# Vector-engine residue step of the transposed MLP input, with per-unit activation buffers laid over the spent MoE weights

A Trainium2 kernel in raw Bass, reviewed for correctness before it was run.

## The reference

~~~python
import numpy as np
import jax
import jax.numpy as jnp
def _softmax(x, axis=-1):
    return jax.nn.softmax(x, axis=axis)
def _gelu(x):
    return jax.nn.gelu(x, approximate=True)
def _silu(x):
    return jax.nn.silu(x)
def _sigmoid(x):
    return jax.nn.sigmoid(x)
def _layernorm(x, axis=-1, eps=1e-05):
    m = jnp.mean(x, axis=axis, keepdims=True)
    v = jnp.var(x, axis=axis, keepdims=True)
    return (x - m) / jnp.sqrt(v + eps)
def _scatter_add(tgt, idx, src, axis=0):
    return tgt.at[idx].add(src)
def _segment_sum(src, seg, n):
    return jax.ops.segment_sum(src, seg, n)
kernel_name = 'mk_flamingo_gated_d2_seqx_r8_8a3694'
def setup_inputs(seed: int=0):
    np.random.seed(seed)
    _w = jnp.asarray
    def _rec_inputs():
        import jax
        import jax.numpy as jnp
        _rk = jax.random.key(seed)
        x = 0.0003765 + 1 * jax.random.normal(jax.random.fold_in(_rk, 1), (8, 128, 256), jnp.float32)
        _lenS = 128 - jax.random.randint(jax.random.fold_in(_rk, 7), (8,), 0, max(1, 128 // 4) + 1, jnp.int32)
        _lenS2 = 128 - jax.random.randint(jax.random.fold_in(_rk, 8), (8,), 0, max(1, 128 // 4) + 1, jnp.int32)
        _ctx_2048P = jax.random.normal(jax.random.fold_in(_rk, 11), (8, 16, 256), jnp.float32)
        _ctx_2048c = jax.random.dirichlet(jax.random.fold_in(_rk, 511), 0.3 * jnp.ones((16,), jnp.float32), (8, 128))
        _ctx_2048t = jnp.einsum('bsk,bkd->bsd', _ctx_2048c, _ctx_2048P)
        _ctx_2048t = _ctx_2048t * jax.lax.rsqrt(jnp.mean(jnp.square(_ctx_2048t)) + 1e-12) * 0.953939
        ctx_2048 = -0.000292821 + 1.00034 * (_ctx_2048t + 0.3 * jax.random.normal(jax.random.fold_in(_rk, 611), (8, 128, 256), jnp.float32))
        _validS = jnp.arange(128)[None, :] < _lenS[:, None]
        _validS2 = jnp.arange(128)[None, :] < _lenS2[:, None]
        _causal = jnp.tril(jnp.ones((128, 128), dtype=bool))
        mask_BxS2_bk0 = jnp.logical_not(jnp.broadcast_to(_validS2[:, :], (8, 128)))
        _g = jax.random.normal(jax.random.fold_in(_rk, 9001), (2, 2), jnp.float32)
        _g = jnp.sign(_g) * jnp.maximum(jnp.abs(_g), 1.0) + (_g == 0) * 1.0
        g_xattn = _g[0]
        g_ffn = _g[1]
        return (x, ctx_2048, mask_BxS2_bk0, g_xattn, g_ffn)
    x, ctx_2048, mask_BxS2_bk0, g_xattn, g_ffn = _rec_inputs()
    def _L0_xattn_setup():
        import jax, jax.numpy as jnp
        import numpy as np
        key = jax.random.key(seed)
        k1, k2, k3, k4, k5 = jax.random.split(key, 5)
        B, D_MODEL, L = (2, 128, 256)
        HEAD_DIM = 8
        H = D_MODEL // HEAD_DIM
        return {'k': jax.random.normal(k1, (B, D_MODEL, L), dtype=jnp.float32), 'v': jax.random.normal(k2, (B, D_MODEL, L), dtype=jnp.float32), 'q': jax.random.normal(k3, (B, D_MODEL, L), dtype=jnp.float32), 'ssm_kernel': jax.random.normal(k4, (H, L), dtype=jnp.float32), 'D': jax.random.normal(k5, (H,), dtype=jnp.float32), 'head_dim': HEAD_DIM}
    _L0_xattn_all = _L0_xattn_setup()
    _L0_xattn_in = {k: v for k, v in _L0_xattn_all.items() if k in ('ssm_kernel', 'D')}
    del _L0_xattn_all
    def _L0_ffn_setup():
        import jax, jax.numpy as jnp
        import numpy as np
        TOP_K = 8
        NEG_INF = -1000000000.0
        key = jax.random.key(seed)
        ks = jax.random.split(key, 6)
        B, S, H, I, E, G, GS = (1, 256, 256, 176, 64, 8, 8)
        sc = 0.02
        return {'hidden_states': jax.random.normal(ks[0], (B, S, H), jnp.float32), 'gate_w': jax.random.normal(ks[1], (E, H), jnp.float32) * sc, 'mask_up_w': jax.random.normal(ks[2], (G, H, GS), jnp.float32) * sc, 'gate_proj_w': jax.random.normal(ks[3], (G, I, H), jnp.float32) * sc, 'up_proj_w': jax.random.normal(ks[4], (G, I, H), jnp.float32) * sc, 'down_proj_w': jax.random.normal(ks[5], (G, H, I), jnp.float32) * sc, 'inv_map': jnp.arange(G * GS, dtype=jnp.int64).reshape(G, GS)}
    _L0_ffn_all = _L0_ffn_setup()
    _L0_ffn_in = {k: v for k, v in _L0_ffn_all.items() if k in ('gate_w', 'mask_up_w', 'gate_proj_w', 'up_proj_w', 'down_proj_w', 'inv_map')}
    del _L0_ffn_all
    def _L1_xattn_setup():
        import jax, jax.numpy as jnp
        import numpy as np
        key = jax.random.key(seed)
        k1, k2, k3 = jax.random.split(key, 3)
        B, S, D, M = (8, 256, 256, 128)
        hidden_states = jax.random.normal(k1, (B, S, D), dtype=jnp.float32)
        memory_tokens = jax.random.normal(k2, (B, M, D), dtype=jnp.float32)
        memory_mask = jax.random.randint(k3, (B, M), 0, 2).astype(jnp.bool_)
        return {'hidden_states': hidden_states, 'memory_tokens': memory_tokens, 'memory_mask': memory_mask}
    _L1_xattn_all = _L1_xattn_setup()
    _L1_xattn_in = {k: v for k, v in _L1_xattn_all.items() if k in ()}
    del _L1_xattn_all
    def _L1_ffn_setup():
        import jax, jax.numpy as jnp
        import numpy as np
        B, S, D, H = (8, 512, 256, 640)
        def ternarize_weight(w):
            abs_mean = jnp.maximum(jnp.mean(jnp.abs(w)), 1e-05)
            thr = 0.7 * abs_mean
            one = jnp.ones((), dtype=w.dtype)
            q = jnp.where(w > thr, one, jnp.where(w < -thr, -one, jnp.zeros((), dtype=w.dtype)))
            return w + jax.lax.stop_gradient(q * abs_mean - w)
        key = jax.random.key(seed)
        k1, k2, k3 = jax.random.split(key, 3)
        x = jax.random.normal(k1, (B, S, D), dtype=jnp.float32)
        w_fc = jax.random.normal(k2, (H, D), dtype=jnp.float32) / np.sqrt(D).astype(np.float32)
        w_proj = jax.random.normal(k3, (D, H), dtype=jnp.float32) / np.sqrt(H).astype(np.float32)
        return {'x': x, 'w_fc': w_fc, 'w_proj': w_proj}
    _L1_ffn_all = _L1_ffn_setup()
    _L1_ffn_in = {k: v for k, v in _L1_ffn_all.items() if k in ('w_fc', 'w_proj')}
    del _L1_ffn_all
    return {'x': x, 'ctx_2048': ctx_2048, 'mask_BxS2_bk0': mask_BxS2_bk0, 'g_xattn': g_xattn, 'g_ffn': g_ffn, 'L0_xattn_ssm_kernel': _L0_xattn_in['ssm_kernel'], 'L0_xattn_D': _L0_xattn_in['D'], 'L0_ffn_gate_w': _L0_ffn_in['gate_w'], 'L0_ffn_mask_up_w': _L0_ffn_in['mask_up_w'], 'L0_ffn_gate_proj_w': _L0_ffn_in['gate_proj_w'], 'L0_ffn_up_proj_w': _L0_ffn_in['up_proj_w'], 'L0_ffn_down_proj_w': _L0_ffn_in['down_proj_w'], 'L0_ffn_inv_map': _L0_ffn_in['inv_map'], 'L1_ffn_w_fc': _L1_ffn_in['w_fc'], 'L1_ffn_w_proj': _L1_ffn_in['w_proj']}
def reference(x, ctx_2048, mask_BxS2_bk0, g_xattn, g_ffn, L0_xattn_ssm_kernel, L0_xattn_D, L0_ffn_gate_w, L0_ffn_mask_up_w, L0_ffn_gate_proj_w, L0_ffn_up_proj_w, L0_ffn_down_proj_w, L0_ffn_inv_map, L1_ffn_w_fc, L1_ffn_w_proj):
    import jax
    import jax.numpy as jnp
    def _L0_xattn_ref(k, v, q, ssm_kernel, D, head_dim):
        import jax, jax.numpy as jnp
        import numpy as np
        B, HD, L = k.shape
        H = HD // head_dim
        fft_size = 2 * L
        k_ = k.reshape(B, H, head_dim, L)
        v_ = v.reshape(B, H, head_dim, L)
        q_ = q.reshape(B, H, head_dim, L)
        kv = jnp.einsum('bhil,bhjl->bijhl', k_, v_)
        kv_f = jnp.fft.rfft(kv, n=fft_size)
        kernel_f = jnp.fft.rfft(ssm_kernel, n=fft_size)
        y = jnp.fft.irfft(kv_f * kernel_f, n=fft_size)[..., :L]
        out = y + kv * D[None, None, None, :, None]
        out = jnp.einsum('bijhl,bhil->bjhl', out, q_)
        out = jnp.transpose(out, (0, 2, 1, 3)).reshape(B, H * head_dim, L)
        return out.astype(k.dtype)
    def _L0_ffn_ref(hidden_states, gate_w, mask_up_w, gate_proj_w, up_proj_w, down_proj_w, inv_map):
        import jax, jax.numpy as jnp
        import numpy as np
        TOP_K = 8
        NEG_INF = -1000000000.0
        B, S, H = hidden_states.shape
        x = hidden_states.reshape(-1, H)
        N = x.shape[0]
        E = gate_w.shape[0]
        scores = jax.nn.softmax(x @ gate_w.T, axis=-1)
        topk_w, topk_idx = jax.lax.top_k(scores, TOP_K)
        w_e = jnp.zeros((N, E), x.dtype).at[jnp.arange(N)[:, None], topk_idx].add(topk_w)
        flat = w_e[:, inv_map]
        scalar = flat.sum(-1)
        soft = jax.nn.softmax(jnp.where(flat == 0, NEG_INF, flat), axis=-1)
        xg = x[:, None, :] + jnp.einsum('ngi,ghi->ngh', soft, mask_up_w)
        g = jnp.einsum('ngh,gih->ngi', xg, gate_proj_w)
        u = jnp.einsum('ngh,gih->ngi', xg, up_proj_w)
        a = jax.nn.silu(g) * u
        d = jnp.einsum('ngi,ghi->ngh', a, down_proj_w)
        y = jnp.einsum('ng,ngh->nh', scalar, d)
        return y.reshape(B, S, H)
    def _L1_xattn_ref(hidden_states, memory_tokens, memory_mask):
        import jax, jax.numpy as jnp
        import numpy as np
        B, S, D = hidden_states.shape
        scale = 1.0 / jnp.sqrt(jnp.asarray(D, hidden_states.dtype))
        scores = jnp.einsum('bsd,bmd->bsm', hidden_states, memory_tokens) * scale
        neg_inf = jnp.asarray(-1e+30, scores.dtype)
        scores = jnp.where(memory_mask[:, None, :], scores, neg_inf)
        attn = jax.nn.softmax(scores, axis=-1)
        readout = jnp.einsum('bsm,bmd->bsd', attn, memory_tokens)
        valid_b = jnp.any(memory_mask, axis=-1)
        out = jnp.where(valid_b[:, None, None], readout, jnp.zeros_like(readout))
        return out
    def _L1_ffn_ref(x, w_fc, w_proj):
        import jax, jax.numpy as jnp
        import numpy as np
        B, S, D, H = (8, 512, 256, 640)
        def ternarize_weight(w):
            abs_mean = jnp.maximum(jnp.mean(jnp.abs(w)), 1e-05)
            thr = 0.7 * abs_mean
            one = jnp.ones((), dtype=w.dtype)
            q = jnp.where(w > thr, one, jnp.where(w < -thr, -one, jnp.zeros((), dtype=w.dtype)))
            return w + jax.lax.stop_gradient(q * abs_mean - w)
        h = jnp.einsum('bsd,hd->bsh', x, ternarize_weight(w_fc))
        h = jnp.square(jax.nn.relu(h))
        return jnp.einsum('bsh,dh->bsd', h, ternarize_weight(w_proj))
    x = x + jnp.tanh(g_xattn[0]) * _L0_xattn_ref(ctx_2048, ctx_2048, _layernorm(x, axis=-1), L0_xattn_ssm_kernel, L0_xattn_D, 8)
    x = x + jnp.tanh(g_ffn[0]) * _L0_ffn_ref(_layernorm(x, axis=-1), L0_ffn_gate_w, L0_ffn_mask_up_w, L0_ffn_gate_proj_w, L0_ffn_up_proj_w, L0_ffn_down_proj_w, L0_ffn_inv_map)
    x = x + jnp.tanh(g_xattn[1]) * _L1_xattn_ref(_layernorm(x, axis=-1), ctx_2048, mask_BxS2_bk0)
    x = x + jnp.tanh(g_ffn[1]) * _L1_ffn_ref(_layernorm(x, axis=-1), L1_ffn_w_fc, L1_ffn_w_proj)
    return x
_drawn_inputs = setup_inputs
def setup_inputs(seed=0):
    import zlib
    import numpy as np
    out = dict(_drawn_inputs(seed))
    spreads = {'g_ffn': (-1.0, 0.6)}
    factors = {'L0_ffn_gate_w': 8.0,
     'L0_ffn_mask_up_w': 8.0,
     'L0_ffn_gate_proj_w': 8.0,
     'L0_ffn_up_proj_w': 8.0,
     'L0_ffn_down_proj_w': 8.0,
     'L1_ffn_w_fc': 7.661,
     'L1_ffn_w_proj': 6.833}
    for name, (base, spread) in spreads.items():
        noise = np.random.default_rng([zlib.crc32(name.encode()), seed]).standard_normal(out[name].shape)
        drawn = base * np.exp(spread * noise) if base else spread * noise
        out[name] = jnp.asarray(drawn.astype(out[name].dtype))
    for name, factor in factors.items():
        out[name] = (out[name] * factor).astype(out[name].dtype)
    return out
~~~

## The kernel before

This version read memory that it had not written, or went out of bounds:

~~~text
RuntimeError: Attempt to read data for sbuf tensor x1t_late0_89 (id: 46) accessed memory that's potentially conflicting with
  - w_split_52 (line 265, 
~~~

Parts that the change does not touch are left out, as marked.

~~~python
import numpy as np
import concourse.bass as bass
from concourse import mybir
F32, F32R, I32, U8 = mybir.dt.float32, mybir.dt.float32r, mybir.dt.int32, mybir.dt.uint8
ALU, ACT, AXX = mybir.AluOpType, mybir.ActivationFunctionType, mybir.AxisListType.X
P = 128
B, L = 8, 256
HEADS, HD = 16, 8
Q = 4
RQ = 2
RUNITS = B // RQ
NE, NG, GS = 64, 8, 8
NI = 176
GI = NG * NI
TILES = GI // P
CW = 2 * NI
NCH = GI // CW
NJ = 640
JT = NJ // P
TAPS = 5
YW = TAPS * HD
NKV = 3
KV_BY_DVE = [(0, 0)]
NPROD = 4
EXT = HD + TAPS - 1
ROWS = HD + 1
KPAD = 384
EPS = 1e-5
PART_TILES = [range(0, 4), range(4, 8), range(8, 11)]
NPART = len(PART_TILES)
WORDS = {"gate": 0, "up": 1}
TERNARY = ["fc", "proj"]
TOE_LOADS = [range(0, 2), range(2, 4), range(4, 8), range(8, 12), range(12, 16)]
UNITS = [range(0, 2), range(2, 4), range(4, 6), range(6, 7), range(7, 8)]
LATE_UNIT = 3
RING_LOADS = ["gate0", "gate1", "gate2", "up0", "up1", "up2", "down0", "down1"]
RING_LAST = {"gate0": ("turn_w", "gate", 1), "gate1": ("turn_w", "gate", 3), "gate2": ("turn_w", "gate", 5),
             "up0": ("turn_w", "up", 1), "up1": ("turn_w", "up", 3), "up2": ("turn_w", "up", 5),
             "down0": ("turn_down", 5), "down1": ("turn_down", 5)}
WARMS = [12, 0, 0]
KEEPS = [2, 1, 4, 2, 3, 1]
TIMES = {
# ... lines 43 to 172 left out
SCHEDULE = make_schedule()
# ... lines 174 to 232 left out
USES = plan_psum()
NORMS = [s[1:] for s in SCHEDULE if s[0] == "stat"]
# ... lines 235 to 253 left out
HIDDEN = [(u, j) for _, u, j in (s for s in SCHEDULE if s[0] == "hidden")]
def build(nc, x, ctx_rows, mask, g_xattn, g_ffn, kernel_rev, skip, gate_w, mask_up_w, gate_p, up_p, down_p, inv_map,
# ... lines 256 to 307 left out
    lag_rows = nc.dram_tensor("lag_rows", (HEADS, KPAD), F32).ap()
# ... lines 309 to 319 left out
    hid_of = [hid_t, hid_t, hid_t] + hid_late
    x1t_of = [x1t, x1t, x1t] + x1t_late
    qt = sb("qt", [P, 2, 2 * P])
    neg = sb("neg", [P, B * P])
# ... lines 324 to 369 left out
    banks = [nc.alloc_psum_tensor(f"bank{k}", [P, 512], F32) for k in range(8)]
    filled = [nc.alloc_semaphore(f"filled{k}") for k in range(8)]
    drained = [nc.alloc_semaphore(f"drained{k}") for k in range(8)]
# ... lines 373 to 466 left out
    with block:
# ... lines 468 to 518 left out
        SMALL = 16 * 4
        @block.tensor
        def _(pe):
# ... lines 522 to 531 left out
            for step in SCHEDULE:
# ... lines 533 to 740 left out
                elif kind == "hidden":
# ... lines 742 to 747 left out
                    for part in range(2):
                        wait_drained(pe, ("turn_1", u), part + 1)
                        for i, j in enumerate(range(2 * jp, min(2 * jp + 2, JT))):
                            for kt in range(2):
                                last = pe.matmul(psum(step)[:, i * n:(i + 1) * n],
                                                 fc_t[:, kt, j * P:(j + 1) * P], x1t_of[u][:, part, kt, 0:n],
                                                 start=part + i + kt == 0,
                                                 stop=part + kt == 2 and 2 * jp + i == min(2 * jp + 1, JT - 1))
# ... lines 756 to 772 left out
        def _(act_e):
# ... lines 774 to 781 left out
            for step in SCHEDULE:
# ... lines 783 to 886 left out
                elif kind == "turn_1":
# ... lines 888 to 891 left out
                    n = P * len(UNITS[u])
                    drain(copy(x1t_of[u][:, 0, :, 0:n], psum(step)[:, 0:2 * n].rearrange("p (t n) -> p t n", t=2)), step)
                elif kind == "top":
                    r = step[1]
# ... lines 896 to 941 left out
                elif kind == "hidden":
                    _, u, jp = step
                    n = HIDDEN.index((u, jp))
                    rows = P * len(UNITS[u])
                    j0, nj = 2 * jp, min(2, JT - 2 * jp)
                    wait_filled(act_e, step)
                    if n == 0:
                        wait_filled(act_e, ("flat", RUNITS - 1))
                        act_e.wait_ge(soft_made, RUNITS)
                    if n >= 2:
                        act_e.wait_ge(hid_sq, n - 1)
                    drain(act_e.activation(relu[:, n % 2, 0:nj * rows], psum(step)[:, 0:nj * rows], ACT.Relu), step)
                    wait_drained(act_e, step)
                    if jp == 0:
                        wait_filled(act_e, ("up", B - 1, NPART - 1) if u >= LATE_UNIT else ("out", u - 1) if u else
                                    ("turn_proj", 2))
                    act_e.activation(hid_of[u][:, j0:j0 + nj, 0, 0:rows], relu[:, n % 2, 0:nj * rows].rearrange(
                        "p (j c) -> p j c", c=rows), ACT.Square).then_inc(hid_hi, 1)
        @block.vector
        def _(dve):
            own = [0]
            def mine(ins):
                own[0] += 1
                ins.then_inc(dve_own, 1)
                dve.wait_ge(dve_own, own[0])
            def residue(dst, key, src, hi, reads=1):
                wait_drained(dve, key, reads)
                drain(dve.tensor_tensor(dst, src, hi.bitcast(F32), ALU.subtract), key)
            dve.wait_ge(consts_made, 4)
            mine(dve.tensor_scalar(pidx[:, 1:2], pidx[:, 0:1], 3, 3, ALU.logical_shift_right, ALU.bitwise_and))
            mine(dve.tensor_copy(pidx_f[:, :], pidx[:, :]))
            for g in range(4):
                last = dve.tensor_scalar(ind[:, 0, g:g + 1], pidx_f[:, 1:2], float(g), None, ALU.is_equal)
            last.then_inc(ind_made, 1)
            pairs = [t[:, :].rearrange("p (n k c) -> p n k c", n=2, c=32) for t in (mix_mat, ident)]
            dve.tensor_tensor(pairs[0], pairs[1][:, :, ::-1, :], pairs[1], ALU.subtract).then_inc(mix_made, 1)
            for step in SCHEDULE:
                kind = step[0]
                if kind == "onehot":
                    dve.wait_ge(small_loaded, SMALL)
                    mine(dve.tensor_scalar(inv_i[:, :], inv_i[:, :], NE - 1, NE - 1, ALU.bitwise_and, ALU.bitwise_and))
                    mine(dve.tensor_copy(inv_f[:, :], inv_i[:, :]))
                    dve.tensor_scalar(onehot[:, :], inv_f[:, :], pidx_f[0:NE, 0:1], None, ALU.is_equal).then_inc(onehot_made, 1)
                elif kind == "mu_lo":
                    dve.wait_ge(mu4_made, 2)
                    dve.tensor_tensor(mu_blocks(0, 1), mu_wide, mu_blocks(0, 0).bitcast(F32), ALU.subtract).then_inc(mu4_made, 1)
                elif kind == "stat":
                    _, which, k = step
                    n = NORMS.index((which, k))
                    rows = batches_of(which, k)
                    updates_of_x(dve, which, k)
                    if n >= 2 and scaled_late(NORMS[n - 2][0]):
                        dve.wait_ge(rstd_done, n - 1)
                    if n >= 2 and by_scalar(*NORMS[n - 2]):
                        dve.wait_ge(shift_made, scalar_norms(n - 1))
                    for i, b in enumerate(rows):
                        if n == 0 and i == 2:
                            dve.wait_ge(x_loaded[0], 16)
                        last = dve.bn_stats(stats[:, n % 2, i, :], x_res[:, b, :])
                    mine(last)
                    for i in range(len(rows)):
                        last = dve.bn_aggr(mv[:, n % 2, i, :], stats[:, n % 2, i, :])
                    if by_scalar(which, k):
                        last.then_inc(stats_done, 1)
                        dve.wait_ge(stats_done, n + 1)
                        dve.tensor_scalar(shift[:, 0, n % 2, 0:len(rows)], mv[:, n % 2, 0:len(rows), 0], -1.0, None,
                                          ALU.mult).then_inc(mean_turned, 1)
                        continue
                    last.then_inc(stats_done, 1)
                elif kind == "norm" and not by_scalar(*step[1:]):
                    _, which, k = step
                    n = NORMS.index((which, k))
                    if scaled_late(which):
                        dve.wait_ge(stats_done, n + 1)
                    else:
                        dve.wait_ge(rstd_done, n + 1)
                    if which == "mix" and k:
                        turned(dve, "mix", 0)
                    elif which == "moe":
                        turned(dve, "mix", 1)
                        if k >= Q // RQ:
                            wait_filled(dve, ("turn_soft", k - Q // RQ))
                    elif which in ("cross", "mlp"):
                        before = [m for m in NORMS[:n] if m[0] in ("cross", "mlp")]
                        if before:
                            turned(dve, *before[-1])
                    if scaled_late(which):
                        for i, b in enumerate(batches_of(which, k)):
                            dve.tensor_scalar(xn1[:, i, :], x_res[:, b, :], mv[:, n % 2, i, 0:1], None,
                                              ALU.subtract).then_inc(normed, 1)
                        continue
                    for i, b in enumerate(batches_of(which, k)):
                        to, rows = xn[:, b % Q, :], x_res[:, b, :]
                        if which == "mix":
                            to = to.rearrange("p (t l) -> p t l", t=2)[:, :, ::-1]
                            rows = rows.rearrange("p (t l) -> p t l", t=2)
                        dve.tensor_scalar(to, rows, mv[:, n % 2, i, 0:1], rstd[:, n % 2, i:i + 1], ALU.subtract,
                                          ALU.mult).then_inc(normed, 1)
                elif step == ("turn_q", 0, 1):
                    wait_filled(dve, step)
                    for dst, src in extended(step):
                        drain(dve.tensor_copy(dst, src), step)
                elif kind == "conv":
                    _, half, h = step
                    if h == 0:
                        for t in range(2):
                            wait_drained(dve, ("turn_q", half, t))
                    hn = half * HEADS + h
                    if hn >= NPROD:
                        dve.wait_ge(folded, (hn - NPROD) // 2 + 1)
                    else:
                        dve.wait_ge(prod_cleared, 1)
                    wait_filled(dve, step)
                    y = psum(step)
                    qb = h * 2 * Q * EXT
                    o = prod[:, hn % NPROD]
                    drain(dve.tensor_tensor(o[:, :, 0:TAPS, 0:HD], view(y, 0, [[YW, 2 * Q], [HD, TAPS], [1, HD]]),
                                            view(q_ext, qb, [[EXT, 2 * Q], [1, TAPS], [1, HD]]), ALU.mult), step)
                    shifted_rows = view(prod, ((hn % NPROD) * 2 * Q * ROWS + TAPS) * HD + 1,
                                        [[ROWS * HD, 2 * Q], [HD + 1, 3], [1, HD]])
                    drain(dve.tensor_tensor(shifted_rows, view(y, HD, [[YW, 2 * Q], [HD, 3], [1, HD]]),
                                            view(q_ext, qb, [[EXT, 2 * Q], [0, 3], [1, HD]]), ALU.mult), step)
                elif kind == "kv" and step[1:] in KV_BY_DVE:
                    _, half, g = step
                    for t in range(2):
                        wait_drained(dve, ("turn_ctx", half, t))
                    make_kv(dve, half, g).then_inc(kv_beside, 1)
                elif kind == "gather":
                    _, half, g = step
                    n = group_no(half, g)
                    dve.wait_ge(folded, n + 1)
                    if half == 1 and g == 0:
                        for p in range(2):
                            wait_filled(dve, ("turn_att", 0, p))
                    dve.tensor_reduce(att[:, :, 2 * g:2 * g + 2].rearrange("p n h j -> p h n j"),
                                      fold[:, n % 2].rearrange("p (h n) j s -> p h n j s", h=2), AXX,
                                      ALU.add).then_inc(gathered, 1)
                elif kind == "turn_att":
                    _, half, p = step
                    b0 = half * Q + 2 * p
                    if half == 0 and p == 0:
                        dve.wait_ge(tanh_done, 1)
                    dve.wait_ge(x_loaded[half], 16)
                    wait_filled(dve, step)
                    rows = x_res[:, b0:b0 + 2, :].rearrange("p b (t l) -> p (b t) l", t=2)
                    drain(dve.scalar_tensor_tensor(out=rows, in0=psum(step).rearrange("p (n l) -> p n l", l=P)[:, :, ::-1],
                                                   scalar=tg[:, 0:1], in1=rows, op0=ALU.mult, op1=ALU.add), step)
                elif kind == "turn_router":
                    residue(router_t[:, :, 1, :], step, psum(step)[:, 0:2 * NE].rearrange("p (t e) -> p t e", t=2),
                            router_t[:, :, 0, :])
                elif kind == "turn_w":
                    _, which, p = step
                    n = P * len(range(2 * p, min(2 * p + 2, TILES)))
                    cols = slice(2 * p * P, 2 * p * P + n)
                    w = WORDS[which]
                    residue(w_split[:, w, :, 1, cols], step, psum(step)[:, 0:2 * n].rearrange("p (t c) -> p t c", t=2),
                            w_split[:, w, :, 0, cols])
                elif kind == "turn_down":
                    p = step[1]
                    n = len(range(2 * p, min(2 * p + 2, TILES)))
                    residue(d_split[:, 2 * p:2 * p + n, 1, :], step,
                            psum(step)[:, 0:n * L].rearrange("p (r c) -> p r c", c=L), d_split[:, 2 * p:2 * p + n, 0, :])
                elif kind == "tern_abs":
                    k = TERNARY.index(step[1])
                    dve.wait_ge(tern_loaded[k], 16)
                    dve.tensor_reduce(tern[:, k, 0:1], tern_w[:, k, :], AXX, ALU.add,
                                      apply_absolute_value=True).then_inc(tern_abs, 1)
                elif kind == "tern_sum":
                    k = TERNARY.index(step[1])
                    wait_filled(dve, step)
                    drain(dve.tensor_scalar(tern[:, k, 1:2], psum(step)[:, 0:1], 1.0 / (NJ * L), 1e-5, ALU.mult, ALU.max),
                          step)
                    wait_drained(dve, step)
                    dve.tensor_scalar(tern[:, k, 2:3], tern[:, k, 1:2], 0.7, None, ALU.mult)
                    mine(dve.tensor_scalar(tern[:, k, 3:4], tern[:, k, 1:2], -0.7, None, ALU.mult))
                    dve.nop().then_inc(tern_thr, 1)
                    if k == 1:
                        dve.wait_ge(tanh_done, 1)
                        mine(dve.tensor_tensor(out_scale[:, 0:1], tern[:, 0, 1:2], tern[:, 0, 1:2], ALU.mult))
                        mine(dve.tensor_tensor(out_scale[:, 1:2], out_scale[:, 0:1], tern[:, 1, 1:2], ALU.mult))
                        dve.tensor_tensor(out_scale[:, 2:3], out_scale[:, 1:2], tg[:, 3:4], ALU.mult).then_inc(scale_made, 1)
                elif kind == "tern_sign":
                    _, name, part = step
                    k = TERNARY.index(name)
                    w = tern_w[:, k, part * NJ:(part + 1) * NJ]
                    dve.wait_ge(tern_low, 2 * k + part + 1)
                    dve.scalar_tensor_tensor(out=w, in0=w, scalar=tern[:, k, 2:3], in1=tern_tmp[:, :], op0=ALU.is_gt,
                                             op1=ALU.subtract).then_inc(tern_made, 1)
                elif kind == "mask":
                    dve.wait_ge(mask_loaded, 16)
                    mixer_free(dve)
                    mine(dve.tensor_reduce(valid[:, 0, :], mask_sb.rearrange("p (b m) -> p b m", b=B), AXX, ALU.max))
                    dve.tensor_scalar(valid[:, 1, :], valid[:, 0, :], tg[:, 1:2], None, ALU.mult).then_inc(valid_made, 1)
                    mine(dve.tensor_scalar(neg[:, :], mask_sb, -1.0, 1e30, ALU.add, ALU.mult))
                elif kind == "turn_x":
                    half, cols = columns_of(step[1])
                    residue(xt[half][:, :, 1, cols], step, psum(step)[:, :].rearrange("p (t n) -> p t n", t=2),
                            xt[half][:, :, 0, cols])
                elif kind == "turn_1":
                    n = P * len(UNITS[step[1]])
                    residue(x1t_of[u][:, 1, :, 0:n], step, psum(step)[:, 0:2 * n].rearrange("p (t n) -> p t n", t=2),
                            x1t_of[u][:, 0, :, 0:n])
                elif kind == "logits":
                    r = step[1]
                    if r == Q // RQ:
                        mixer_free(dve)
                    wait_filled(dve, step)
                    z = psum(step)[:, 0:RQ * 2 * NE].rearrange("p (q a e) -> p q e a", q=RQ, a=2)
                    r0 = rts[r][:, 0, :].rearrange("p (q e) -> p q e", q=RQ)
                    r1 = rts[r][:, 1, :].rearrange("p (q e) -> p q e", q=RQ)
                    drain(dve.tensor_reduce(r1, z, AXX, ALU.add), step)
                    wait_drained(dve, step)
                    mine(dve.tensor_reduce(nmax[:, 0:RQ], r1, AXX, ALU.max, negate=True))
                    dve.tensor_tensor(r0, r1, nmax[:, 0:RQ].unsqueeze(2).broadcast_to([P, RQ, NE]),
                                      ALU.add).then_inc(shifted, 1)
                elif kind == "top":
                    r = step[1]
                    v = [rts[r][:, k, :].rearrange("p (q e) -> p q e", q=RQ) for k in range(4)]
                    dve.wait_ge(router_exp, r + 1)
                    mine(dve.tensor_reduce(rsum[:, 0, 0:RQ], v[0], AXX, ALU.add))
                    mine(dve.reciprocal(rsum[:, 1, 0:RQ], rsum[:, 0, 0:RQ]))
                    mine(dve.tensor_tensor(v[1], v[0], rsum[:, 1, 0:RQ].unsqueeze(2).broadcast_to([P, RQ, NE]), ALU.mult))
                    for q in range(RQ):
                        last = dve.max(top8[:, q, :], v[1][:, q, :])
                    mine(last)
                    for q in range(RQ):
                        last = dve.match_replace(v[2][:, q, :], top8[:, q, :], v[1][:, q, :], 0.0)
                    mine(last)
                    dve.tensor_tensor(v[3], v[1], v[2], ALU.subtract).then_inc(chosen, 1)
                elif kind == "flat":
                    r = step[1]
                    rt = [rts[r][:, k, :] for k in range(4)]
                    wait_filled(dve, step)
                    f = psum(step)[:, 0:RQ * NE]
                    f3 = f.rearrange("p (n s) -> p n s", s=GS)
                    dst = scal[:, r * RQ:(r + 1) * RQ, :].rearrange("p q g -> p (q g)")
                    drain(dve.tensor_reduce(dst, f3, AXX, ALU.add), step)
                    drain(dve.tensor_scalar(rt[0], f, 0.0, -1e9, ALU.is_equal, ALU.mult), step)
                    wait_drained(dve, step, 2)
                    drain(dve.tensor_tensor(rt[2], f, rt[0], ALU.add), step)
                    wait_drained(dve, step)
                    v2 = rt[2].rearrange("p (n s) -> p n s", s=GS)
                    v1 = rt[1].rearrange("p (n s) -> p n s", s=GS)
                    mine(dve.tensor_reduce(gmax[:, 0, 0:RQ * NG], v2, AXX, ALU.max))
                    dve.tensor_tensor(v1, v2, gmax[:, 0, 0:RQ * NG].unsqueeze(2).broadcast_to([P, RQ * NG, GS]),
                                      ALU.subtract).then_inc(soft_shifted, 1)
                elif kind == "soft":
                    r = step[1]
                    v1 = rts[r][:, 1, :].rearrange("p (n s) -> p n s", s=GS)
                    v0 = rts[r][:, 0, :].rearrange("p (n s) -> p n s", s=GS)
                    dve.wait_ge(soft_exp, r + 1)
                    mine(dve.tensor_reduce(gmax[:, 1, 0:RQ * NG], v1, AXX, ALU.add))
                    mine(dve.reciprocal(gmax[:, 2, 0:RQ * NG], gmax[:, 1, 0:RQ * NG]))
                    mine(dve.tensor_tensor(v0, v1, gmax[:, 2, 0:RQ * NG].unsqueeze(2).broadcast_to([P, RQ * NG, GS]),
                                           ALU.mult))
                    src = rts[r][:, 0, :].rearrange("p (n c) -> p n c", c=32).unsqueeze(2).broadcast_to([P, 2 * RQ, 2, 32])
                    wait_filled(dve, ("turn_x", r))
                    q0 = 2 * ((r * RQ) % Q)
                    parts = soft_parts[:, q0:q0 + 2 * RQ]
                    mine(dve.tensor_copy(parts[:, :, 0:2, :].bitcast(F32R), src))
                    dve.tensor_tensor(parts[:, :, 2:4, :].bitcast(F32R), src, parts[:, :, 0:2, :],
                                      ALU.subtract).then_inc(soft_made, 1)
                elif kind == "chunk":
                    _, b, c = step
                    n = b * NPART + c
                    wait_drained(dve, ("gate", b, c))
                    wait_filled(dve, ("up", b, c))
                    if n == 0:
                        wait_filled(dve, ("turn_down", 5))
                    if b:
                        wait_filled(dve, ("turn_a", b - 1, c))
                    for g, whole, here in cut(c, NI):
                        drain(dve.scalar_tensor_tensor(out=act[:, whole], in0=silu[:, n % 2, here], scalar=scal[:, b, g:g + 1],
                                                       in1=psum(("up", b, c))[:, here], op0=ALU.mult,
                                                       op1=ALU.mult), ("up", b, c))
                elif kind == "turn_a":
                    _, b, c = step
                    r = PART_TILES[c]
                    residue(a_t[:, r.start:r.stop, 1, :], step,
                            psum(step)[:, 0:len(r) * P].rearrange("p (r n) -> p r n", n=P), a_t[:, r.start:r.stop, 0, :])
                elif kind == "down":
                    b = step[1]
                    wait_filled(dve, step)
                    drain(dve.scalar_tensor_tensor(out=x_res[:, b, :], in0=psum(step)[:, 0:L], scalar=tg[:, 2:3],
                                                   in1=x_res[:, b, :], op0=ALU.mult, op1=ALU.add), step)
                    if b < B - 1:
                        wait_drained(dve, step, 1)
                        drain(dve.scalar_tensor_tensor(out=x_res[:, b, :], in0=psum(step)[:, L:2 * L], scalar=tg[:, 2:3],
                                                       in1=x_res[:, b, :], op0=ALU.mult, op1=ALU.add), step)
                elif kind == "scores":
                    u = step[1]
                    wait_filled(dve, step)
                    if u:
                        wait_filled(dve, ("turn_p", u - 1))
                    bs = UNITS[u]
                    n = len(bs)
                    dve.wait_ge(rstd_done, NORMS.index(("cross", u)) + 1)
                    for k, b in enumerate(bs):
                        drain(dve.scalar_tensor_tensor(out=s_att[:, k, :], in0=psum(step)[:, k * P:(k + 1) * P],
                                                       scalar=late[:, 0, u, k:k + 1], in1=neg[:, b * P:(b + 1) * P],
                                                       op0=ALU.mult, op1=ALU.add), step)
                    wait_drained(dve, step)
                    dve.tensor_reduce(nmax1[:, 0:n], s_att[:, 0:n, :], AXX, ALU.max, negate=True).then_inc(s_shifted, 1)
                elif kind == "read":
                    u = step[1]
                    bs = UNITS[u]
                    wait_filled(dve, step)
                    dve.wait_ge(rv_made, u + 1)
                    for k, b in enumerate(bs):
                        drain(dve.scalar_tensor_tensor(out=x_res[:, b, :], in0=psum(step)[:, k * L:(k + 1) * L],
                                                       scalar=rv[:, u % 2, 1, k:k + 1], in1=x_res[:, b, :], op0=ALU.mult,
                                                       op1=ALU.add), step)
                elif kind == "hidden":
                    _, u, jp = step
                    n = HIDDEN.index((u, jp))
                    rows = P * len(UNITS[u])
                    w = min(2, JT - 2 * jp) * rows
                    wait_drained(dve, step)
                    if n == 0:
                        wait_filled(dve, ("flat", RUNITS - 1))
                        dve.wait_ge(soft_made, RUNITS)
                    if n >= 2:
                        dve.wait_ge(hid_lo, n - 1)
                    dve.tensor_tensor(hsq[:, n % 2, 0:w], relu[:, n % 2, 0:w], relu[:, n % 2, 0:w],
                                      ALU.mult).then_inc(hid_sq, 1)
                elif kind == "hid_lo":
                    _, u, jp = step
                    n = HIDDEN.index((u, jp))
                    rows = P * len(UNITS[u])
                    j0, nj = 2 * jp, min(2, JT - 2 * jp)
                    dve.wait_ge(hid_hi, n + 1)
                    dve.wait_ge(hid_sq, n + 1)
                    dve.tensor_tensor(hid_of[u][:, j0:j0 + nj, 1, 0:rows],
                                      hsq[:, n % 2, 0:nj * rows].rearrange("p (j c) -> p j c", c=rows),
                                      hid_of[u][:, j0:j0 + nj, 0, 0:rows].bitcast(F32), ALU.subtract).then_inc(hid_lo, 1)
                elif kind == "out":
                    u = step[1]
                    wait_filled(dve, step)
                    dve.wait_ge(gain_made, u + 1)
                    for k, b in enumerate(UNITS[u]):
                        drain(dve.scalar_tensor_tensor(out=x_res[:, b, :], in0=psum(step)[:, k * L:(k + 1) * L],
                                                       scalar=gain[:, u, k:k + 1], in1=x_res[:, b, :], op0=ALU.mult,
                                                       op1=ALU.add), step)
        @block.gpsimd
        def _(pool):
            pool.memset(ones[:, :], 1.0).then_inc(consts_made, 1)
            pool.iota(pidx[:, 0:1], pattern=[[0, 1]], base=0, channel_multiplier=1)
            pool.memset(mhalf[:, :], -0.5)
            pool.memset(minus1[:, :], -1.0)
            pool.wait_ge(consts_made, 1)
            pool.affine_select(out=ident[:, :], in_=ones[:, :], compare_op=ALU.is_equal, fill=0.0, base=0,
                               pattern=[[1, P]], channel_multiplier=-1).then_inc(consts_made, 1)
            pool.wait_ge(consts_made, 2)
            pool.nop().then_inc(consts_made, 2)
            pool.memset(mu_blocks(1, 1).bitcast(F32), 0.0).then_inc(mu4_cleared, 1)
            pool.memset(view(prod, TAPS * HD, [[ROWS * HD, NPROD * 2 * Q], [HD + 1, 3]]), 0.0).then_inc(prod_cleared, 1)
            pool.wait_ge(lags_loaded, 32)
            pool.tensor_tensor(lags[:, L - 1:L], lags[:, L - 1:L], skip_sb[:, :], ALU.add).then_inc(lags_made, 1)
            for step in SCHEDULE:
                kind = step[0]
                if kind == "stat":
                    n = NORMS.index(step[1:])
                    rows = len(batches_of(*step[1:]))
                    pool.wait_ge(stats_done, n + 1)
                    which, k = step[1:]
                    if which == "cross":
                        pool.tensor_scalar(ve[:, n % 2, 0:rows], mv[:, n % 2, 0:rows, 1], EPS, float(L), ALU.add,
                                           ALU.mult).then_inc(pool_own, 1)
                    else:
                        pool.tensor_scalar(ve[:, n % 2, 0:rows], mv[:, n % 2, 0:rows, 1], EPS, None, ALU.add).then_inc(pool_own, 1)
                    pool.wait_ge(pool_own, n + 1)
                    if scaled_late(which):
                        pool.tensor_tensor(late[:, int(which == "mlp"), k, 0:rows], ve[:, n % 2, 0:rows],
                                           (minus1 if which == "mlp" else mhalf)[:, 0:rows], ALU.pow).then_inc(rstd_done, 1)
                    else:
                        users = [m for m in NORMS[n % 2:n:2] if not scaled_late(m[0])]
                        if users:
                            wait_normed(pool, *users[-1])
                        pool.tensor_tensor(rstd[:, n % 2, 0:rows], ve[:, n % 2, 0:rows], mhalf[:, 0:rows], ALU.pow).then_inc(rstd_done, 1)
                        if by_scalar(which, k):
                            pool.wait_ge(rstd_done, n + 1)
                            pool.wait_ge(mean_turned, scalar_norms(n + 1))
                            pool.tensor_tensor(shift[:, 1, n % 2, 0:rows], shift[:, 0, n % 2, 0:rows], rstd[:, n % 2, 0:rows],
                                               ALU.mult).then_inc(shift_made, 1)
                elif kind == "tern_sign":
                    _, name, part = step
                    k = TERNARY.index(name)
                    pool.wait_ge(tern_thr, k + 1)
                    if k or part:
                        pool.wait_ge(tern_made, 2 * k + part)
                    pool.tensor_scalar(tern_tmp[:, :], tern_w[:, k, part * NJ:(part + 1) * NJ], tern[:, k, 3:4], None,
                                       ALU.is_lt).then_inc(tern_low, 1)
                elif kind == "turn_p":
                    u = step[1]
                    bs = UNITS[u]
                    n = len(bs)
                    pool.wait_ge(s_exp, bs.stop)
                    pool.wait_ge(valid_made, 1)
                    if u >= 2:
                        wait_drained(pool, ("read", u - 2))
                    pool.tensor_tensor(rv[:, u % 2, 0, 0:n], esum[:, u % 2, 0:n], minus1[:, 0:n],
                                       ALU.pow).then_inc(esum_turned, 1)
# ... lines 1344 to 1373 left out
def kernel(**inputs):
# ... lines 1375 to 1387 left out
    args = {n: nc.dram_tensor(f"in_{n}", v.shape, mybir.dt.from_np(v.dtype), kind="ExternalInput").ap()
            for n, v in arrays.items()}
    out = nc.dram_tensor("out_x", (B, P, L), F32, kind="ExternalOutput").ap()
# ... lines 1391 to 1394 left out
~~~

## The change

The last block's MLP runs in units of one or two batches. Units 0 to 2 share the buffers `x1t` and `hid_t`, while units 3 and 4 get private ones that reuse SBUF held earlier by `w_split`. For each unit ScalarE copies the transposed rows out of PSUM as the high float32r part, and VectorE writes the rounding residue beside it as the low part. The change makes the VectorE step choose its buffer from the unit number carried in the schedule step, so both parts land in the tile that the `hidden` matmuls of that unit read.

~~~diff
--- before.py
+++ after.py
@@ -1138,10 +1138,10 @@
                     residue(xt[half][:, :, 1, cols], step, psum(step)[:, :].rearrange("p (t n) -> p t n", t=2),
                             xt[half][:, :, 0, cols])
                 elif kind == "turn_1":
                     n = P * len(UNITS[step[1]])
-                    residue(x1t_of[u][:, 1, :, 0:n], step, psum(step)[:, 0:2 * n].rearrange("p (t n) -> p t n", t=2),
-                            x1t_of[u][:, 0, :, 0:n])
+                    residue(x1t_of[step[1]][:, 1, :, 0:n], step, psum(step)[:, 0:2 * n].rearrange("p (t n) -> p t n", t=2),
+                            x1t_of[step[1]][:, 0, :, 0:n])
                 elif kind == "logits":
                     r = step[1]
                     if r == Q // RQ:
                         mixer_free(dve)
~~~

## The check

The check is the build for the chip, then a run in the instruction-level simulator with its race detector on. The run must end, and the outputs must be finite and agree with the reference within bounds. The ways it can end:

A. it passes
B. a data race: two accesses to the same memory (SBUF, PSUM or DRAM) that nothing orders, a PSUM bank conflict among them
C. a semaphore race: a wait that different increments can meet, or an increment or clear that is not ordered with a wait and can change what the wait sees
D. deadlock or hang: instructions wait on each other for ever, whether the build finds the cycle, the simulator stops, or the run times out
E. NaN or inf turns up in an output or on the way
F. wrong values: finite, but they differ from the reference by more than the check allows
G. a read of memory that was never written or still holds another tile's data, or an access out of bounds
H. the build refuses the kernel: no space, an operand or instruction that the hardware rules do not allow, or a check of the builder such as low-precision accumulation
I. the chip stops the program with an error

## The review, before the run

**The edited index.** In the VectorE loop, `turn_1` sets `n` from `step[1]` but assigns no `u`. The old `x1t_of[u]` therefore used whatever `scores`, `read`, `hidden`, `hid_lo` or `out` had last left. Units 0 to 2 all map to `x1t`, so a stale value below 3 did no harm there.

For unit 3 with a stale `u` below 3, the residue went to `x1t`. PE's `x1t_of[u][:, part, kt, 0:n]` with `part` 1 then met bytes last written as `w_split`, which is the reported message. Writer and reader now use the same index.

**Other uses of `u`.** Every other VectorE branch shown that uses `u` assigns it from `step`. ScalarE's `turn_1` computes `len(UNITS[u])` after four hidden lines, so `u` is presumably set there. PE's `hidden` passes `("turn_1", u)` to its wait, so its `u` presumably follows the step too.

**Shapes.** Units 3 and 4 have one batch, so n = 128. The output is [128, 2, 128], the PSUM view `0:256` splits into t = 2 by 128, and the high part has the same shape. Units 0 to 2 have n = 256, which fills the 512-column bank and needs the wider `x1t`. The index now pairs the wide tile with the wide unit.

**Order of the residue.** `residue` begins with `wait_drained(dve, key, reads)`, so VectorE follows ScalarE's copy of the high part. It then drains, and PE waits for `part + 1` drains before reading that part. The change alters no increment or wait: each `turn_1` bank use still has one ScalarE drain and one VectorE drain.

**Reuse of `x1t`, units 0 to 2.** The low part must not overwrite data that `hidden` of the previous unit still reads. VectorE inherits whatever ScalarE waited for before its copy. That wait is in hidden lines, but the order is the one the old version had for these units.

**Reuse of `w_split`, units 3 and 4.** The low part must follow the last `up` matmul. It follows ScalarE's copy, which follows PE's `turn_1`. PE completes matmuls in program order, so either a schedule with `up` of batch 7 first or a wait in the hidden lines is enough.

For the hidden activations the wait is visible: `("up", B - 1, NPART - 1) if u >= LATE_UNIT`. VectorE's `hid_lo` comes after `hid_hi`, so it inherits that order.

**Late hidden tiles.** With `JT` = 5, jp = 0, 1, 2 covers j = 0-1, 2-3 and 4. ScalarE writes part 0 and VectorE part 1 of all five for 128 rows. Nothing is left holding `w_split` bytes if `out` reads those columns.

**Ping-pong buffers.** Five units by three steps give n = 0 to 14. `relu[:, n % 2]` is protected against VectorE's read by `hid_sq >= n - 1`, and `hsq[:, n % 2]` by `hid_lo >= n - 1`. Both hold across the move to the late buffers.

**PSUM accumulation.** `start=part + i + kt == 0` fires once per bank. The second column group finds its bits clear and overwrites, which the Trainium skill's PSUM page describes as a valid idiom. Matmul stop is reached at part 1, kt 1 and the last i.

**Numerics.** The low part is PSUM minus the rounded high part, as in the other splits. The ternary weights are exact, so high plus low keeps near-float32 accuracy.

**Least trust.** The overlay itself: ScalarE's hidden waits in `turn_1`, and where the schedule puts `up` of batch 7 relative to `turn_1` of unit 3. A wrong order there would give a race, a second ownership error, or a ScalarE wait that PE cannot satisfy. The old run seems to have reached a read of `x1t_late0` without any such report, which speaks for the order. Units 3 and 4 from that point on were probably never executed.

Chances: A 0.78, B 0.06, C 0.01, D 0.03, E 0.01, F 0.04, G 0.05, H 0.01, I 0.01.

Forecast: A.

## The result

The version passed the check.

## Why

**The edited index decides it.** The two versions differ only in `x1t_of[u]` against `x1t_of[step[1]]` in the vector engine's `turn_1` branch. The version before stopped on a read of `x1t_late0_89` over bytes that conflicted with `w_split_52`, and this one passes. The branch sets `n` from `step[1]` but never assigns `u`, so the old subscript held what the last of `scores`, `read`, `hidden`, `hid_lo` or `out` had left. Both operands now follow the step.

**Which read failed in the old run** is not settled, because the tool text is cut off and the schedule is left out. There are two candidates:
- With a stale unit below 3 at `turn_1` of unit 3, part 1 of `x1t_late0` stayed unwritten, and PE read it through `x1t_of[u][:, part, kt, 0:n]` with `part` 1.
- With a stale unit of 3 at an earlier unit's `turn_1`, the residue itself read part 0 of `x1t_late0` before ScalarE had written it, provided the tile's width allowed the slice.

The same edit removes both.

**High part before low part.** `residue` opens with `wait_drained(dve, key, reads)`, so VectorE subtracts only after ScalarE's copy of that step has completed. PE then takes `wait_drained(pe, ("turn_1", u), part + 1)`: one drain for part 0, two for part 1. Asking for one drain in both trips would let PE read the low part before or while it is written: a data race, or in the late tiles possibly another refused read (not run).

**Both operands moved together.** Had only the destination been re-indexed, the low part would have been PSUM minus another tile's high part wherever the stale `u` named another tile. That would have given wrong values or another refused read (not run).

**Units 3 and 4 over spent weights.** The old message shows that `x1t_late0` shares bytes with `w_split`. Every late write must follow the last matmul that reads those weights. For the hidden activations the wait stands in ScalarE's branch: `wait_filled(act_e, ("up", B - 1, NPART - 1) if u >= LATE_UNIT else ...`. VectorE's part follows through `dve.wait_ge(hid_hi, n + 1)`. For `x1t_late` the ordering lies in lines left out; the pass with the race detector on shows that it holds, not which line does it.

**Two-deep buffers.** Five units by three values of `jp` give n from 0 to 14. ScalarE refills `relu[:, n % 2]` after `act_e.wait_ge(hid_sq, n - 1)`, which means the square of n - 2 is done. VectorE refills `hsq[:, n % 2]` after `dve.wait_ge(hid_lo, n - 1)`, which means the subtraction of n - 2 is done. For `relu`, which another engine reads, a threshold one lower would allow an overwrite in flight (not run).

**Accumulation in the shared bank.** `start=part + i + kt == 0` is true for one matmul per step, so the second column group is never cleared under way. Starting once per `i` at part 0, kt 0 would clear the first group's bits. On the chip its part 1 products would then replace its part 0 sum instead of adding to it (not run).

**Numerics.** Low is PSUM minus the rounded high, read from the tile ScalarE wrote for the same unit. The check passed; the size of the remaining error is not shown.

## On a chip

No run on a chip is shown. The `hidden` step relies on the first matmul's `start` clearing the written-bits, not the data, of the whole bank; the Trainium skill's PSUM page reports that as measured on trn2 and says a mistake there gives wrong numbers without an error. Whether float32r rounding on the chip matches the simulator's in the high and low split rests on nothing shown.

## The review in hindsight

The forecast was right. The step that decided it was seeing that `turn_1` on VectorE "assigns no `u`", followed by the search through the other branches that use `u`, each of which sets it from `step`. The drain counts then closed the link from ScalarE to VectorE to PE.

There is one gap. After "For unit 3 with a stale `u` below 3", the review calls PE's read of part 1 "the reported message". The message as printed names the tile and the `w_split` it conflicts with, not the instruction that read, and a stale `u` of 3 at an earlier unit's `turn_1` would let the residue's own read of part 0 name the same tile, provided the tile's width allowed the slice. The review did not weigh that route.

It matters for the later remark that the old run's progress "speaks for the order" of the overlay: on the second route the old run need not have reached unit 3's `turn_1`. If that route was open, that support was weaker than stated; the remaining doubt was rightly placed on the lines left out.

## What to carry to other kernels

In an unrolled schedule where one long loop has a branch per step kind, check that each branch assigns every step-dependent name it uses from its own step. Once an earlier step has set the name, Python keeps that value and gives no error. The slip can stay silent while several indices map to one shared buffer, so recheck every subscript when some units get buffers of their own. When a tool message names a tile but not the instruction that read it, list all instructions that could have read it before drawing conclusions about how far the run got.
